# A change to a kernel

A Trainium2 kernel in Tile for eight cores. Each change is traced through the code before it is run; then its result is given, and at the end why.

## The inputs

From the reference program:

~~~python
kernel_name = 'mk_xattn_ffn_d1_seqx_r8_828e6c'
~~~

The reference program's inputs, by name, type and shape, before any split over the cores:

~~~text
x: bfloat16 [64, 128, 128]
ctx_768: bfloat16 [64, 77, 96]
L0_xattn_q_w: bfloat16 [128, 128]
L0_xattn_q_b: bfloat16 [128]
L0_xattn_kv_w: bfloat16 [96, 256]
L0_xattn_kv_b: bfloat16 [256]
L0_xattn_proj_w: bfloat16 [128, 128]
L0_xattn_proj_b: bfloat16 [128]
L0_ffn_gamma: bfloat16 [128]
L0_ffn_beta: bfloat16 [128]
L0_ffn_router_w: bfloat16 [8, 128]
L0_ffn_W1: bfloat16 [8, 128, 512]
L0_ffn_W2: bfloat16 [8, 512, 128]
~~~

## The kernel

This version passes the check below.

~~~python
import numpy as np
import ml_dtypes
from concourse import mybir, bass
from concourse.libnrt import PhysicalAddress, logical_to_physical_core_id
from concourse.kernels.custom_comms.operand import get_peer_info
SH = ("core_a", "core_b", "hbm")
def input_shard_spec():
    return {"x": (SH, None, None), "ctx_768": (SH, None, None)}
def route_to_rank0(arm, rank):
    base = arm.logical - arm.logical % 8
    src, dst = (PhysicalAddress.from_phys(logical_to_physical_core_id(base + r, arm.node_id_4, trn_type="TRN2"),
                                          node_id=arm.node_id_4) for r in (rank, 0))
    return get_peer_info(src, dst)
def kernel(tc, ins, outs):
    nc = tc.nc
    bf = mybir.dt.bfloat16
    f32 = mybir.dt.float32
    AF = mybir.ActivationFunctionType
    OP = mybir.AluOpType
    AX = mybir.AxisListType
    x, ctx = ins["x"], ins["ctx_768"]
    out = outs[0]
    B, N, D, M, C, H, E, F = 8, 128, 128, 77, 96, 16, 8, 512
    scale = 8.0 ** -0.5
    mk_d = nc.inline_tensor(np.eye(128).astype(ml_dtypes.bfloat16))
    mf_d = nc.inline_tensor(np.eye(128, dtype=np.float32))
    from contextlib import ExitStack
    with ExitStack() as st:
        cp = st.enter_context(tc.sbuf_pool(name="cp", bufs=1))
        wk = st.enter_context(tc.sbuf_pool(name="wk", bufs=2))
        ps = st.enter_context(tc.psum_pool(name="ps", bufs=1))
        ET = mybir.EngineType
        st.enter_context(tc.manual_schedule(engines={ET.PE, ET.Activation, ET.DVE, ET.Pool, ET.SP}))
        def pA(name):
            return ps.tile([128, 2, 512], f32, name=name, tag="A", bufs=3)
        def pS(name, tag, dt=f32):
            return ps.tile([128, 512 if dt == f32 else 1024], dt, name=name, tag=tag, bufs=1)
        xs = cp.tile([128, B, D], bf, name="xs")
        cs = cp.tile([M, B, C], bf, name="cs")
        qw = cp.tile([D, D], bf, name="qw")
        kvw = cp.tile([C + 1, 2 * D], bf, name="kvw")
        cols = cp.tile([128, 3], bf, name="cols")
        idb = cp.tile([128, 128], bf, name="idb")[:]
        idf = cp.tile([128, 128], f32, name="idf")[:]
        qbr = cp.tile([1, D], bf, name="qbr")
        pb = cp.tile([128, D], bf, name="pb")
        pw = cp.tile([D, D], bf, name="pw")
        rw = cp.tile([E, D], bf, name="rw")
        w1 = cp.tile([D, E, F], bf, name="w1")
        w2 = cp.tile([128, E, 4, D], bf, name="w2")
        xr = x[:, :, :].rearrange("b n d -> n b d")
        cr = ctx[:, :, :].rearrange("b m c -> m b c")
        w1r = ins["L0_ffn_W1"][:, :, :].rearrange("e d f -> d e f")
        w2r = ins["L0_ffn_W2"][:, :, :].rearrange("e (c f) d -> f e c d", f=128)
        nc.sync.dma_start(out=xs[:, 0:1], in_=xr[:, 0:1])
        nc.scalar.dma_start(out=cs[:, 0:2], in_=cr[:, 0:2])
        nc.sync.dma_start(out=idb, in_=mk_d[:, :])
        nc.scalar.dma_start(out=kvw[0:C], in_=ins["L0_xattn_kv_w"][:, :])
        nc.sync.dma_start(out=qw[:], in_=ins["L0_xattn_q_w"][:, :])
        nc.gpsimd.dma_start(out=kvw[C:C + 1], in_=ins["L0_xattn_kv_b"][:].unsqueeze(0))
        nc.sync.dma_start(out=xs[:, 1:2], in_=xr[:, 1:2])
        nc.sync.dma_start(out=cs[:, 2:8], in_=cr[:, 2:8])
        nc.sync.dma_start(out=xs[:, 2:4], in_=xr[:, 2:4])
        nc.gpsimd.dma_start(out=qbr[:], in_=ins["L0_xattn_q_b"][:].unsqueeze(0))
        nc.sync.dma_start(out=xs[:, 4:8], in_=xr[:, 4:8])
        nc.sync.dma_start(out=idf, in_=mf_d[:, :])
        nc.sync.dma_start(out=pw[:], in_=ins["L0_xattn_proj_w"][:, :])
        nc.sync.dma_start(out=pb[:], in_=ins["L0_xattn_proj_b"][:].unsqueeze(0).to_broadcast([128, D]))
        nc.sync.dma_start(out=cols[:, 1:2], in_=ins["L0_ffn_gamma"][:].unsqueeze(1))
        nc.sync.dma_start(out=cols[:, 2:3], in_=ins["L0_ffn_beta"][:].unsqueeze(1))
        nc.sync.dma_start(out=rw[:], in_=ins["L0_ffn_router_w"][:, :])
        for e0 in range(0, E, 4):
            nc.sync.dma_start(out=w1[:, e0:e0 + 4], in_=w1r[:, e0:e0 + 4])
            for e in range(e0, e0 + 4):
                nc.sync.dma_start(out=w2[:, e], in_=w2r[:, e])
        every = nc.dram_tensor("every", [8, B, N, D], bf)
        zt = cp.tile([128, 1, 1024], bf, name="zt")
        nc.gpsimd.memset(zt[:], 0.0)
        nc.sync.dma_start(out=every[:, :, :, :].flatten().rearrange("(p c f) -> p c f", p=128, f=1024),
                          in_=zt[:].to_broadcast([128, 8, 1024]))
        nh = cp.tile([128, 8], f32, name="nh")
        nc.gpsimd.memset(nh[:], -0.5)
        dummy = cp.tile([128, 1], f32, name="dummy")
        nc.scalar.activation(dummy[:], nh[:, 0:1], AF.Exp)
        mx = cp.tile([128, 3, 2, 4, 2, 16], bf, name="mx")
        qwp = cp.tile([D, 2, 4, 2, 16], bf, name="qwp")
        qbp = cp.tile([1, 2, 4, 2, 16], bf, name="qbp")
        one = cp.tile([1, 1], bf, name="one")
        ctxT = cp.tile([C + 1, B * M], bf, name="ctxT")
        v9 = cp.tile([M, B, H, 9], bf, name="v9")
        qbs = cp.tile([128, 2], f32, name="qbs")
        colf = cp.tile([128, 2], f32, name="colf")
        gam, bet = colf[:, 0:1], colf[:, 1:2]
        rwT = cp.tile([D, E], bf, name="rwT")
        xb = cp.tile([128, B, D], f32, name="xb")
        st1 = cp.tile([128, B, 6], f32, name="st1")
        mv1 = cp.tile([128, B, 2], f32, name="mv1")
        r1 = cp.tile([128, B], f32, name="r1")
        xn = cp.tile([128, B, D], bf, name="xn")
        xnT = cp.tile([D, B * N], bf, name="xnT")
        qT = cp.tile([128, 2, B * N], bf, name="qT")
        kb = cp.tile([128, B, 4, M], bf, name="kb")
        kwm = cp.tile([C + 1, 4, D], bf, name="kwm")
        nc.vector.memset(kwm[:], 0.0)
        for j in range(2):
            nc.vector.memset(kwm[C:C + 1].rearrange("c (s j) (g k) -> c s j g k", j=2, k=32)[:, :, j, :, 16 * j + 8], 1.0)
        nc.vector.memset(ctxT[C:C + 1, :], 1.0)
        nc.vector.memset(qwp[:], 0.0)
        nc.vector.memset(qbp[:], 0.0)
        nc.vector.memset(one[:], 1.0)
        nc.vector.memset(v9[:, :, :, 8:9], 1.0)
        nc.vector.memset(mx[:], 0.0)
        def q_pad(dst, src, eng):
            for k in range(2):
                eng.tensor_copy(dst[:, k, :, :, 0:8], src[:].rearrange("d (g s j k) -> d s g j k", g=4, s=2, j=2)[:, k])
        def kwm_build():
            for j in range(4):
                src = kvw[:, 0:D].rearrange("c (g k) -> c g k", g=4)[:, :, 8 * j:8 * j + 8]
                dst = kwm[:, j].rearrange("c (g k) -> c g k", g=4)[:, :, 16 * (j % 2):16 * (j % 2) + 8]
                nc.scalar.copy(dst, src)
        def ln_stats(b0, b1):
            for b in range(b0, b1):
                nc.vector.bn_stats(st1[:, b], xs[:, b])
            for b in range(b0, b1):
                nc.vector.bn_aggr(mv1[:, b], st1[:, b])
            nc.vector.tensor_scalar(r1[:, b0:b1], mv1[:, b0:b1, 1], 1e-5, None, op0=OP.add)
            nc.gpsimd.tensor_tensor(r1[:, b0:b1], r1[:, b0:b1], nh[:, 0:b1 - b0], op=OP.pow)
        def ln_apply(b0, b1, eng):
            for b in range(b0, b1):
                eng.tensor_scalar(xn[:, b], xs[:, b], mv1[:, b, 0:1], r1[:, b:b + 1], op0=OP.subtract, op1=OP.mult)
        def q_t(b0, b1, tag):
            tp = pS("tp", tag, bf)
            for b in range(b0, b1):
                nc.tensor.transpose(tp[:, (b - b0) * 128:(b - b0 + 1) * 128], xn[:, b], idb)
            nc.scalar.copy(xnT[:, b0 * 128:b1 * 128], tp[:, 0:(b1 - b0) * 128])
        def q_bias(tag):
            qbt = pS("qbt", tag)
            for k in range(2):
                nc.tensor.matmul(qbt[:, k:k + 1], lhsT=qbp[:, k].rearrange("o g j k -> o (g j k)"), rhs=one[:], start=True, stop=True)
            nc.vector.tensor_scalar(qbs[:], qbt[:, 0:2], scale, None, op0=OP.mult)
        def q_mm(b0, b1, tag):
            w = (b1 - b0) * 128
            if tag == "A":
                o = [pA("qp")[:, 0, 0:w], pS("qp", "M")[:, 0:w]]
            else:
                t = pS("qp", tag)
                o = [t[:, k * w:(k + 1) * w] for k in range(2)]
            for k in range(2):
                nc.tensor.matmul(o[k], lhsT=qwp[:, k].rearrange("d g j k -> d (g j k)"), rhs=xnT[:, b0 * 128:b1 * 128], start=True, stop=True)
            for k in range(2):
                dst = qT[:, k, b0 * 128:b1 * 128]
                if tag == "A" and k == 1:
                    nc.vector.tensor_scalar(dst, o[k], scale, qbs[:, k:k + 1], op0=OP.mult, op1=OP.add)
                else:
                    nc.scalar.activation(dst, o[k], AF.Identity, bias=qbs[:, k:k + 1], scale=scale)
        def c_t(b0, b1, tag, copy):
            ctp = pS("ctp", tag, bf)
            for b in range(b0, b1):
                nc.tensor.transpose(ctp[0:C, (b - b0) * 78:(b - b0) * 78 + M], cs[:, b], idb[0:M, 0:M])
            copy(ctxT[0:C, b0 * M:b1 * M].rearrange("c (b m) -> c b m", m=M),
                 ctp[0:C, 0:78 * (b1 - b0)].rearrange("c (b m) -> c b m", m=78)[:, :, 0:M])
        def k_mm(b0, b1, copy, js):
            w = (b1 - b0) * M
            for j0 in js:
                kp = pA("kp")
                for j in range(2):
                    nc.tensor.matmul(kp[:, j, 0:w], lhsT=kwm[:, j0 + j], rhs=ctxT[:, b0 * M:b1 * M], start=True, stop=True)
                copy(kb[:, b0:b1, j0:j0 + 2].rearrange("p b j m -> p j b m"), kp[:, :, 0:w].rearrange("p j (b m) -> p j b m", m=M))
        def k_mm1(b0, b1, j, tag, copy):
            w = (b1 - b0) * M
            kp = pS("kp1", tag)
            nc.tensor.matmul(kp[:, 0:w], lhsT=kwm[:, j], rhs=ctxT[:, b0 * M:b1 * M], start=True, stop=True)
            copy(kb[:, b0:b1, j], kp[:, 0:w].rearrange("p (b m) -> p b m", m=M))
        def v_mm(b0, b1, tag, with_rw=False):
            vp = pS("vp", tag)
            if with_rw:
                nc.tensor.matmul(vp[:, 384:384 + E], lhsT=rw[:], rhs=idb[0:E, 0:E], start=True, stop=True)
            for b in range(b0, b1):
                nc.tensor.matmul(vp[0:M, (b - b0) * 128:(b - b0 + 1) * 128], lhsT=ctxT[:, b * M:(b + 1) * M],
                                 rhs=kvw[:, D:2 * D], start=True, stop=True)
            nc.scalar.copy(v9[:, b0:b1, :, 0:8], vp[0:M, 0:(b1 - b0) * 128].rearrange("m (b h d) -> m b h d", h=H, d=8))
            if with_rw:
                nc.scalar.copy(rwT[:], vp[:, 384:384 + E])
        x1 = cp.tile([128, B, D], f32, name="x1")
        st2 = cp.tile([128, B, 6], f32, name="st2")
        mv2 = cp.tile([128, B, 2], f32, name="mv2")
        va = cp.tile([128, 4, 2, 2], f32, name="va")
        ra = cp.tile([128, 4, 2, 2], f32, name="ra")
        zs = cp.tile([128, B, D], f32, name="zs")
        mr = cp.tile([128, 4, 2], f32, name="mr")
        res = cp.tile([128, B, D], f32, name="res")
        nbf = cp.tile([D, B * N], bf, name="nbf")
        lg = cp.tile([128, B, E], f32, name="lg")
        S_of, nm_of, P_of, O_of, on_of, ot_of, nf_of = {}, {}, {}, {}, {}, {}, {}
        def s_mm(b, u):
            S = pA("S")
            S_of[b, u] = S
            for k in range(2):
                for gg in range(2):
                    g = 2 * u + gg
                    nc.tensor.matmul(S[:, gg, k * 2 * M:(k + 1) * 2 * M], lhsT=qT[32 * g:32 * g + 32, k, b * 128:(b + 1) * 128],
                                     rhs=kb[32 * g:32 * g + 32, b, 2 * k:2 * k + 2].rearrange("p j m -> p (j m)"), start=True, stop=True)
        def s_max(b, u):
            S = S_of[b, u]
            nc.vector.tensor_reduce(mx[:, b % 3, :, 2 * u:2 * u + 2, :, 8].rearrange("p s g j -> p g s j"), S[:, :, 0:4 * M].rearrange("p g (s j m) -> p g s j m", s=2, m=M),
                                    op=OP.max, axis=AX.X, negate=True)
        def nm_t(b):
            S = S_of[b, 1]
            for k in range(2):
                nc.tensor.matmul(S[:, k, 320:448], lhsT=mx[:, b % 3, k].rearrange("p g j k -> p (g j k)"), rhs=idb,
                                 start=True, stop=True)
        def nm_add(b):
            qa = wk.tile([128, 2, 128], bf, name="qa")
            nc.vector.tensor_tensor(qa[:], S_of[b, 1][:, :, 320:448], qT[:, :, b * 128:(b + 1) * 128], op=OP.add)
            nm_of[b] = qa
        def t_mm(b, u):
            T = pA("T")
            qa = nm_of[b]
            for j in range(4):
                for gg in range(2):
                    g = 2 * u + gg
                    nc.tensor.matmul(T[0:M, gg, j * 128:(j + 1) * 128], lhsT=kb[32 * g:32 * g + 32, b, j],
                                     rhs=qa[32 * g:32 * g + 32, j // 2], start=True, stop=True)
            P = wk.tile([M, 2, 512], bf, name="P", bufs=3)
            nc.scalar.activation(P[:], T[0:M], AF.Exp)
            P_of[b, u] = P
        def pv(b, u):
            if b % 2 == 0 and u == 0:
                O_of[b // 2] = pS("O", "O")
            O, P = O_of[b // 2], P_of[b, u]
            for gg in range(2):
                for j in range(4):
                    h = (2 * u + gg) * 4 + j
                    c0 = (b % 2) * 144 + h * 9
                    nc.tensor.matmul(O[:, c0:c0 + 9], lhsT=P[:, gg, j * 128:(j + 1) * 128], rhs=v9[:, b, h],
                                     start=True, stop=True)
        def norm(p):
            Ov = O_of[p][:, 0:288].rearrange("p (h d) -> p h d", d=9)
            rec = wk.tile([128, 2 * H, 1], f32, name="rec")
            nc.vector.reciprocal(rec[:], Ov[:, :, 8:9])
            on = wk.tile([128, 2 * H, 8], bf, name="on")
            nc.vector.tensor_tensor(on[:], Ov[:, :, 0:8], rec[:].to_broadcast([128, 2 * H, 8]), op=OP.mult)
            on_of[p] = on
        def o_t(p, z_of=None, tag="M", defer=False):
            tl = pS("otp", tag)
            if z_of is not None:
                z_mm(z_of, tl, 256)
            on = on_of[p][:].rearrange("p h d -> p (h d)")
            for i in range(2):
                nc.tensor.matmul(tl[:, i * 128:(i + 1) * 128], lhsT=on[:, i * 128:(i + 1) * 128], rhs=idb, start=True, stop=True)
            if z_of is not None:
                z_out(z_of, tl, 256)
            ot = wk.tile([128, 256], bf, name="ot")
            ot_of[p] = ot
            copy = lambda: (nc.scalar.copy if p < 2 else nc.vector.tensor_copy)(ot[:], tl[:, 0:256])
            if defer:
                return copy
            copy()
        def proj(p, z_of=None):
            pr = slice(2 * p, 2 * p + 2)
            pp = pS("pp", "M")
            if z_of is not None:
                z_mm(z_of, pp, 256)
            for i in range(2):
                nc.tensor.matmul(pp[:, i * 128:(i + 1) * 128], lhsT=ot_of[p][:, i * 128:(i + 1) * 128], rhs=pw[:], start=True, stop=True)
            nc.vector.tensor_tensor(x1[:, pr], pp[:, 0:256].rearrange("p (b d) -> p b d", d=D), xb[:, pr], op=OP.add)
            return pp
        def stat2(p):
            for b in (2 * p, 2 * p + 1):
                nc.vector.bn_stats(st2[:, b], x1[:, b])
        def stat2b(p):
            pr = slice(2 * p, 2 * p + 2)
            return [lambda b=b: nc.vector.bn_aggr(mv2[:, b], st2[:, b]) for b in (2 * p, 2 * p + 1)] + [
                lambda: nc.vector.tensor_scalar(va[:, p, :, 0], mv2[:, pr, 1], 1e-5, None, op0=OP.add),
                lambda: nc.vector.tensor_scalar(va[:, p, :, 1], mv2[:, pr, 1], 1.0 + 1e-5, 1e-10, op0=OP.mult, op1=OP.add)]
        def rstd2(p, aggr=True):
            pr = slice(2 * p, 2 * p + 2)
            if aggr:
                for f in stat2b(p):
                    f()
            nc.gpsimd.tensor_tensor(ra[:, p].rearrange("p b k -> p (b k)"), va[:, p].rearrange("p b k -> p (b k)"), nh[:, 0:4], op=OP.pow)
            if p < 1:
                zscale(p, nc.gpsimd)
        def resid(p):
            pr = slice(2 * p, 2 * p + 2)
            nc.gpsimd.tensor_tensor(mr[:, p], mv2[:, pr, 0], ra[:, p, :, 0], op=OP.mult)
            nc.gpsimd.tensor_scalar(ra[:, p, :, 0], ra[:, p, :, 0], 1.0, None, op0=OP.add)
            for i in range(2):
                b = 2 * p + i
                nc.gpsimd.tensor_scalar(res[:, b], x1[:, b], ra[:, p, i, 0:1], mr[:, p, i:i + 1], op0=OP.mult, op1=OP.subtract)
        def zscale(p, eng=nc.vector):
            for i in range(2):
                b = 2 * p + i
                eng.tensor_scalar(zs[:, b], x1[:, b], mv2[:, b, 0:1], ra[:, p, i, 1:2], op0=OP.subtract, op1=OP.mult)
        def z_mm(p, tl, c0):
            for i in range(2):
                nc.tensor.transpose(tl[:, c0 + i * 128:c0 + (i + 1) * 128], zs[:, 2 * p + i], idf)
        def z_out(p, tl, c0):
            nf = wk.tile([128, 256], f32, name="nf")
            if p < 1:
                nc.scalar.activation(nf[:], tl[:, c0:c0 + 256], AF.Identity, bias=bet, scale=gam)
                nc.gpsimd.tensor_copy(nbf[:, 0:256], nf[:])
            else:
                nc.vector.tensor_scalar(nf[:], tl[:, c0:c0 + 256], gam, bet, op0=OP.mult, op1=OP.add)
            hi = nbf[:, p * 256:(p + 1) * 256]
            if p > 0:
                nc.vector.tensor_copy(hi, nf[:])
            lo = wk.tile([128, 256], bf, name="lo")
            (nc.vector if p == 3 else nc.gpsimd).tensor_tensor(lo[:], nf[:], hi, op=OP.subtract)
            lo_of[p] = lo
        lo_of = {}
        m8 = cp.tile([128, B, 8], f32, name="m8")
        def logit(p0, p1, z_of=None, tag="M"):
            tl = pS("lp", tag)
            if z_of is not None:
                z_mm(z_of, tl, 256)
            n = 2 * (p1 - p0)
            for i in range(n):
                o = tl[:, i * E:(i + 1) * E]
                b = 2 * p0 + i
                nc.tensor.matmul(o, lhsT=nbf[:, b * 128:(b + 1) * 128], rhs=rwT[:], start=True, stop=False)
                nc.tensor.matmul(o, lhsT=lo_of[b // 2][:, (i % 2) * 128:(i % 2 + 1) * 128], rhs=rwT[:], start=False, stop=True)
            nc.vector.tensor_copy(lg[:, 2 * p0:2 * p1], tl[:, 0:n * E].rearrange("p (b e) -> p b e", e=E))
            for b in range(2 * p0, 2 * p1):
                nc.vector.max(m8[:, b], lg[:, b])
            if z_of is not None:
                z_out(z_of, tl, 256)
        le = cp.tile([128, B, E], f32, name="le")
        lt = cp.tile([128, 4, E], f32, name="lt")
        sm = cp.tile([128, B, 1], f32, name="sm")
        sel = cp.tile([128, B, E], f32, name="sel")
        wd = cp.tile([128, B, E], f32, name="wd")
        def router_e(g):
            q = slice(4 * g, 4 * g + 4)
            nc.vector.tensor_tensor(le[:, q], lg[:, q], m8[:, q, 0:1].to_broadcast([128, 4, E]), op=OP.subtract)
            nc.scalar.activation(le[:, q], le[:, q], AF.Tanh, scale=0.5 / 1.5)
        def router_w(g):
            q = slice(4 * g, 4 * g + 4)
            bc = lambda t: t.to_broadcast([128, 4, E])
            return [
                lambda: nc.vector.tensor_scalar(lt[:], le[:, q], -1.0, 1.0, op0=OP.mult, op1=OP.add),
                lambda: nc.vector.tensor_tensor(sel[:, q], lg[:, q], bc(m8[:, q, 1:2]), op=OP.is_ge),
                lambda: nc.vector.reciprocal(lt[:], lt[:]),
                lambda: nc.vector.scalar_tensor_tensor(le[:, q], le[:, q], 1.0, lt[:], op0=OP.add, op1=OP.mult),
                lambda: nc.vector.tensor_reduce(sm[:, q], le[:, q], op=OP.add, axis=AX.X),
                lambda: nc.vector.tensor_tensor(sel[:, q], sel[:, q], le[:, q], op=OP.mult),
                lambda: nc.vector.reciprocal(sm[:, q], sm[:, q]),
                lambda: nc.vector.tensor_tensor(wd[:, q], sel[:, q], bc(sm[:, q]), op=OP.mult),
            ]
        def weave(steps, others, every_n=2):
            others = list(others)
            for i, step in enumerate(steps):
                step()
                if others and i % every_n == every_n - 1:
                    others.pop(0)()
            for o in others:
                o()
        yb = cp.tile([128, B, D], bf, name="yb")
        hs_of = {}
        groups = [(0, 4), (4, 7), (7, 8)]
        def mm1(g, e, c2s=(0, 1)):
            b0, b1 = groups[g]
            w = (b1 - b0) * 128
            if 0 in c2s:
                hs_of[g, e] = wk.tile([128, 4, 512], bf, name="hs", bufs=6)
            hs = hs_of[g, e]
            rhs = nbf[:, b0 * 128:b1 * 128]
            if w == 128:
                hp = pA("hp")
                for c in range(4):
                    nc.tensor.matmul(hp[:, 0, c * 128:(c + 1) * 128], lhsT=w1[:, e, c * 128:(c + 1) * 128], rhs=rhs, start=True, stop=True)
                nc.scalar.activation(hs[:, :, 0:128], hp[:, 0].rearrange("p (c n) -> p c n", c=4), AF.Silu)
                return
            for c2 in c2s:
                hp = pA("hp")
                for c in range(2):
                    nc.tensor.matmul(hp[:, c, 0:w], lhsT=w1[:, e, (2 * c2 + c) * 128:(2 * c2 + c + 1) * 128], rhs=rhs, start=True, stop=True)
                nc.scalar.activation(hs[:, 2 * c2:2 * c2 + 2, 0:w], hp[:, :, 0:w], AF.Silu)
        hps = []
        def mm1_first(p, cs=(0, 1, 2, 3)):
            if p == 0:
                hps.append(pA("hp"))
                if len(cs) == 4:
                    hps.append(pA("hp"))
            for c in cs:
                nc.tensor.matmul(hps[c // 2][:, c % 2, p * 256:(p + 1) * 256], lhsT=w1[:, 0, c * 128:(c + 1) * 128],
                                 rhs=nbf[:, p * 256:(p + 1) * 256], start=True, stop=True)
            if p == 1:
                hs_of[0, 0] = wk.tile([128, 4, 512], bf, name="hs", bufs=6)
                for c2 in range(2):
                    nc.scalar.activation(hs_of[0, 0][:, 2 * c2:2 * c2 + 2], hps[c2][:], AF.Silu)
        def mm2(g, e, tag=None, defer=False):
            b0, b1 = groups[g]
            hs = hs_of[g, e]
            yp = pA("yp")[:, 0] if tag == "A" else pS("yp", tag or "MO"[e % 2])
            adds = []
            for t in range(b1 - b0):
                for c in range(4):
                    nc.tensor.matmul(yp[:, t * 128:(t + 1) * 128], lhsT=hs[:, c, t * 128:(t + 1) * 128], rhs=w2[:, e, c],
                                     start=(c == 0), stop=(c == 3))
            for t in range(b1 - b0):
                b = b0 + t
                y, w = yp[:, t * 128:(t + 1) * 128], wd[:, b, e:e + 1]
                def add(b=b, y=y, w=w):
                    nc.vector.scalar_tensor_tensor(res[:, b] if e < E - 1 else yb[:, b], y, w, res[:, b], op0=OP.mult, op1=OP.add)
                adds.append(add)
            if defer:
                return adds
            for add in adds:
                add()
        ov = out[:, :, :].rearrange("(r b) n d -> r b (n d)", r=8)
        def finish(k, b0, b1):
            dst = every[:, b0:b1]
            for arm in tc.SwitchCoreId([ET.Pool, ET.SP], n=256):
                rank = arm.logical % 8
                if rank == 0:
                    for b in range(b0, b1):
                        nc.sync.dma_start(out=out[b], in_=yb[:, b])
                    if k == 0:
                        cc.wait_entry_barrier(synchronizes=[every[:, :, :, :]])
                    inc = sum(route_to_rank0(arm, r).peer_dma_mask.bit_count() for r in range(1, 8)) * (b1 - b0)
                    cc.wait_inc(cc.sems[k], inc, acquire=[dst])
                    for b in range(b0, b1):
                        nc.sync.dma_start(out=ov[1:8, b], in_=every[1:8, b].rearrange("r n d -> r (n d)"))
                    continue
                peer = route_to_rank0(arm, rank)
                for b in range(b0, b1):
                    cc.remote_dma(every[rank, b], yb[:, b], remote_sem=cc.sems[k], pid=peer.peer_pid,
                                  routing_id=peer.peer_routing_id, dma_engine_mask=peer.peer_dma_mask)
        V, S, G = nc.vector.tensor_copy, nc.scalar.copy, nc.gpsimd
        ln_stats(0, 1)
        kwm_build()
        c_t(0, 2, "O", V)
        ln_apply(0, 1, nc.vector)
        q_pad(qwp, qw, nc.vector)
        q_pad(qbp, qbr, G)
        ln_stats(1, 2)
        k_mm(0, 2, V, (0,))
        q_t(0, 1, "M")
        k_mm(0, 2, S, (2,))
        q_bias("O")
        q_mm(0, 1, "A")
        c_t(2, 8, "O", S)
        ln_apply(1, 2, nc.vector)
        ln_stats(2, 4)
        ln_apply(2, 4, G)
        s_mm(0, 0)
        s_mm(0, 1)
        q_t(1, 2, "M")
        s_max(0, 0)
        s_max(0, 1)
        q_mm(1, 2, "M")
        v_mm(0, 2, "O")
        k_mm(2, 8, S, (0,))
        nm_t(0)
        nm_add(0)
        k_mm1(2, 8, 2, "O", S)
        s_mm(1, 0)
        q_t(2, 4, "M")
        s_max(1, 0)
        G.tensor_copy(colf[:], cols[:, 1:3])
        for b in range(6):
            odd = b % 2 == 1
            t_mm(b, 0)
            s_mm(b + 1, 1)
            if b == 0:
                q_mm(2, 4, "M")
            if b > 0:
                pv(b - 1, 1)
            s_max(b + 1, 1)
            if b == 0:
                k_mm1(2, 8, 3, "O", V)
            if b == 1:
                v_mm(5, 8, "M", True)
                ln_stats(6, 8)
                ln_apply(6, 8, G)
                G.tensor_tensor(xb[:], xs[:], pb[:].unsqueeze(1).to_broadcast([128, B, D]), op=OP.add)
            if b == 2:
                q_mm(4, 6, "M")
            if b == 4:
                q_mm(6, 8, "M")
            if not odd and b >= 2:
                norm(b // 2 - 1)
            if odd and b >= 3:
                proj((b - 3) // 2)
                stat2((b - 3) // 2)
            t_mm(b, 1)
            nm_t(b + 1)
            nm_add(b + 1)
            if b == 0:
                ln_stats(4, 6)
                ln_apply(4, 6, G)
            if b == 4:
                rstd2(0)
            s_mm(b + 2, 0)
            pv(b, 0)
            if b == 5:
                rstd2(1)
            s_max(b + 2, 0)
            if b == 0:
                v_mm(2, 5, "M")
            if b == 1:
                q_t(4, 6, "M")
            if b == 2 or b == 4:
                o_t(b // 2 - 1)
            if b == 3:
                q_t(6, 8, "M")
            if b == 5:
                tl = pS("ztp", "M")
                z_mm(0, tl, 0)
                z_out(0, tl, 0)
        t_mm(6, 0)
        s_mm(7, 1)
        pv(5, 1)
        s_max(7, 1)
        zscale(1)
        t_mm(6, 1)
        resid(0)
        nm_t(7)
        nm_add(7)
        mm1_first(0, (0, 1))
        norm(2)
        t_mm(7, 0)
        tl = pS("ztp", "M")
        z_mm(1, tl, 0)
        t_mm(7, 1)
        z_out(1, tl, 0)
        resid(1)
        pv(6, 0)
        pv(6, 1)
        mm1_first(0, (2, 3))
        mm1_first(1)
        pv(7, 0)
        o_t(2)
        pv(7, 1)
        norm(3)
        logit(0, 2)
        router_e(0)
        mm1(0, 1, (0,))
        proj(2)
        stat2(2)
        mm1(0, 1, (1,))
        cc = st.enter_context(tc.collective(replica_groups=[list(range(8))], shared_outs=[every[:, :, :, :]], sems=3))
        oc = o_t(3, tag="O", defer=True)
        weave(router_w(0), stat2b(2) + [oc], 1)
        rstd2(2, False)
        resid(2)
        mm2(0, 0, "M")
        mm1(0, 2)
        zscale(2)
        mm2(0, 1, "O")
        mm1(0, 3)
        pp = proj(3, 2)
        z_out(2, pp, 256)
        stat2(3)
        rstd2(3)
        resid(3)
        mm1(0, 4)
        mm2(0, 2, "O")
        mm1(0, 5)
        mm2(0, 3, "M")
        zscale(3)
        mm1(0, 6)
        mm2(0, 4, "O")
        mm2(0, 5, "M")
        logit(2, 3, z_of=3, tag="O")
        mm1(0, 7)
        ya = mm2(0, 6, "M", True)
        mm1(1, 0, (0,))
        ya[0]()
        ya[1]()
        logit(3, 4, tag="O")
        router_e(1)
        ya[2]()
        ya[3]()
        mm1(1, 0, (1,))
        mm1(1, 1, (0,))
        weave(router_w(1), mm2(0, 7, "O", True))
        finish(0, 0, 4)
        for e in range(1, E):
            mm1(1, e, (1,) if e == 1 else (0, 1))
            mm2(1, e - 1)
            if e in (3, 6):
                mm1(2, e // 3 - 1)
        mm1(2, 2)
        mm2(1, 7)
        finish(1, 4, 7)
        for e in range(3, E):
            mm1(2, e)
            mm2(2, e - 3, "A" if e == 4 else None)
        for e in range(5, E):
            mm2(2, e, "A" if e > 5 else None)
        finish(2, 7, 8)
~~~

## The check

Each version is built for the chip and then run in the instruction-level simulator with its race detector on. The run must end, and the outputs must be finite and agree with the reference within bounds. A version can fail by a data race, a semaphore race, a deadlock, NaN or inf, wrong values, a read of memory that it has not written, or a refusal by the build. The simulator fills memory that was never written with NaN and refuses most reads of bytes that still belong to an earlier tile. Tile gives a tile its slot at its first write; tiles of one tag take their slots in the order in which the code first writes them, while other ready work may be reordered; a deadlock over slots is found when the kernel is built.

## Change 1, to the kernel above

~~~diff
--- before.py
+++ after.py
@@ -31,8 +31,10 @@
         ps = st.enter_context(tc.psum_pool(name="ps", bufs=1))
         ET = mybir.EngineType
         st.enter_context(tc.manual_schedule(engines={ET.PE, ET.Activation, ET.DVE, ET.Pool, ET.SP}))
+        a_slot = [0]
         def pA(name):
-            return ps.tile([128, 2, 512], f32, name=name, tag="A", bufs=3)
+            a_slot[0] = (a_slot[0] + 1) % 3
+            return ps.tile([128, 2, 512], f32, name=name, tag="A%d" % a_slot[0], bufs=1)
         def pS(name, tag, dt=f32):
             return ps.tile([128, 512 if dt == f32 else 1024], dt, name=name, tag=tag, bufs=1)
         xs = cp.tile([128, B, D], bf, name="xs")
@@ -379,9 +381,8 @@
         hps = []
         def mm1_first(p, cs=(0, 1, 2, 3)):
             if p == 0:
+                a_slot[0] += len(hps)
                 hps.append(pA("hp"))
-                if len(cs) == 4:
-                    hps.append(pA("hp"))
             for c in cs:
                 nc.tensor.matmul(hps[c // 2][:, c % 2, p * 256:(p + 1) * 256], lhsT=w1[:, 0, c * 128:(c + 1) * 128],
                                  rhs=nbf[:, p * 256:(p + 1) * 256], start=True, stop=True)
@@ -521,17 +522,17 @@
         mm1_first(0, (0, 1))
         norm(2)
         t_mm(7, 0)
+        t_mm(7, 1)
         tl = pS("ztp", "M")
         z_mm(1, tl, 0)
-        t_mm(7, 1)
         z_out(1, tl, 0)
         resid(1)
         pv(6, 0)
         pv(6, 1)
         mm1_first(0, (2, 3))
+        o_t(2)
         mm1_first(1)
         pv(7, 0)
-        o_t(2)
         pv(7, 1)
         norm(3)
         logit(0, 2)
~~~

### Trace

1. The diff, hunk by hunk.
 - `pA`: one tag "A" with `bufs=3` becomes tags "A0" to "A2" with `bufs=1`, chosen by the counter `a_slot`; the shape stays [128, 2, 512] f32.
 - `mm1_first`: at `p == 0` it adds `len(hps)` to `a_slot`, then takes one tile; the `len(cs) == 4` branch is gone.
 - Tail: `t_mm(7, 1)` moves ahead of `z_mm(1, tl, 0)` (PSUM tag M, PE order, pool tile P).
 - Tail: `o_t(2)` moves ahead of `mm1_first(1)` and `pv(7, 0)` (tag M, tiles `on`, `ot`).

2. Space. A tile is 2 × 512 × 4 = 4096 bytes, two banks. Three tags take 6 banks, and M and O take one each: 8 of the 8 banks the Trainium skill gives PSUM. No other call uses a literal tag "A": `q_mm` and `mm2` test it and call `pA`. Closed.

3. First trips. Call 1 makes the counter 1. `kp` js 0: #1, A1. `kp` js 2: #2, A2. `qp`: #3, A0. S(0,0): #4, A1. S(0,1): #5, A2. `kp` of `k_mm(2, 8, S, (0,))`: #6, A0. S(1,0): #7, A1. Each reuses the tile three calls back. #4 needs the V copy of #1 and #7 needs `s_max(0, 0)`; both are already emitted. #5 and #6 likewise follow the copies out of #2 and #3.

4. Does the loop ever take a slot whose last reader comes later? Each trip takes T(b,0), S(b+1,1), T(b,1), S(b+2,0). T(b,0) reuses S(b,1), last read by `nm_add(b)` in the preceding trip, or before the loop for b=0. S(b+1,1) reuses T(b-1,1), read by its Exp (for b=0 it reuses #6, already copied). T(b,1) reuses S(b+1,0), read by `s_max(b + 1, 0)`. S(b+2,0) reuses T(b,0), read by Exp. All readers precede. The late write of `nm_t(b + 1)` goes into S(b+1,1) and is followed by `nm_add(b + 1)` before that slot is taken again. Trips 0, 3 and 5 follow this one pattern.

5. Tail numbers. The loop uses #8 to #31. T(6,0) is #32, A2; S(7,1) #33, A0; T(6,1) #34, A1; first hp #35, A2; T(7,0) #36, A0, after `nm_add(7)`; T(7,1) #37, A1, after the Exp of T(6,1). At `mm1_first(0, (2, 3))` the counter is 1, `len(hps)` is 1, giving 2, and `pA` gives A0. That is T(7,0)'s slot, needing only its Exp. Without the skip it would be A2, still held by `hps[0]`, whose Silu is emitted later; the added line avoids that cycle.

6. Afterwards `mm1(0, 1, (0,))` takes A1, from T(7,1), and `(1,)` takes A2, from `hps[0]`, after the Silu in `mm1_first(1)`. A0 follows, after the second Silu. Later `hp` and `yp` tiles have their readers emitted at once, since every deferred `mm2` uses M or O.

7. Is `hps` still complete? Calls (0,1) and (2,3) each append one; no call with `p == 0` passes four. Halves 0:256 and 256:512 of both banks are written before Silu reads `hps[c2][:]`. Each matmul is a complete group, so clearing written-bits of the bank loses no partial sum.

8. Can the earlier `t_mm(7, 1)` lock ACT? P has 3 buffers: P(7,1) reuses P(6,0), read by `pv(6, 0)`, later on PE. Exp(7,1) therefore waits for PE to pass T(7,1), `z_mm(1)` and `pv(6, 0)`. `z_mm(1)` needs `zscale(1)` on DVE and the M slot freed by `z_out(0)`'s ACT read, which is ahead of Exp(7,1). `pv(6, 0)` needs P(6,0) and O freed by `norm(2)`. None needs anything behind Exp(7,1) on ACT; `z_out(1)` evacuates on DVE. No cycle.

9. The moved `o_t(2)`: `on_of[2]` comes from `norm(2)`, earlier. Its M tile waits for `z_out(1)`'s DVE read. The `p < 2` test sends the copy to DVE, ahead of `norm(3)`. `ot` has two buffers; the reused one was read by `proj(0)`. `hp` A0 before it on PE needs Exp(7,0), which precedes Exp(7,1). `mm1_first(1)` needs `nbf` from `z_out(1)`, also emitted earlier. The next M tile, in `logit(0, 2)`, follows the copy. Nothing depends on a later PE instruction.

10. No operand changes engine, dtype or address form, and the arithmetic is unchanged. `finish` and its semaphores are untouched. The riskiest access is the second `hp` tile; `a_slot[0] += len(hps)` places it on A0, freed by Exp(7,0). The forecast is a pass.

Verdict before the run: it passes the check (chance of passing: 93 in 100).

### Result

The version passed the check.

## Why change 1 passed

A near version deadlocked:

~~~text
concourse.bass_interp.DeadlockException: Deadlock detected!
Tile hp_831 (needed by I-832, InstMatmult from kernel.py::388) is waiting for a slot of tag 'A2' of pool 'ps' (bufs=1); all of that tag's slots are held by hp_773.
If the tiles on a line above must be live at the same time, raise bufs= for their tag or give some of them another tag.
Core 0, ins I-833, InstMatmult from kernel.py::388 deadlocked waiting for instruction I-832, InstMatmult from kernel.py::388 to start in instruction I-833
Core 0, ins I-835, InstMatmult from kernel.py::252 deadlocked waiting for instruction I-833, InstMatmult from kernel.py::388 to start in instruction I-835
[cut]
~~~

From that version to this one:

~~~diff
--- before.py
+++ after.py
@@ -382,7 +382,6 @@
         def mm1_first(p, cs=(0, 1, 2, 3)):
             if p == 0:
+                a_slot[0] += len(hps)
                 hps.append(pA("hp"))
-                if len(cs) == 4:
-                    hps.append(pA("hp"))
             for c in cs:
                 nc.tensor.matmul(hps[c // 2][:, c % 2, p * 256:(p + 1) * 256], lhsT=w1[:, 0, c * 128:(c + 1) * 128],
~~~

The easiest place to break is the second `hp` tile. With one slot per tag, a new tile's first write waits for the last reader of the tile before it in that tag, three `pA` calls back unless the counter skips, so that reader must not itself wait for anything behind the write. Two `hp` tiles must live together, because `mm1_first(1)` emits the Silu for both only after writing their second halves.

Calls before `mm1_first(0, (2, 3))` number 37: 7 before the loop, 24 in it, then T(6,0), S(7,1), T(6,1), the first `hp` (#35, A2), T(7,0) (#36, A0) and T(7,1) (#37, A1). Plain rotation would give the second `hp` A2 again. `a_slot[0] += len(hps)` adds 1, so it gets A0, which needs only T(7,0)'s Exp, already emitted.

The near version lacks that line, and its message names the pair: hp_831 waits for tag 'A2', held by hp_773. The Silu that would free hp_773 needs the `mm1_first(1)` matmuls, which the code emits after I-832 on the same engine. I-832 therefore never starts, and I-833 and I-835 wait behind it. The `len(cs) == 4` branch it still has is never taken, since both `p == 0` calls pass two indices.

The deciding rule, one slot per tag held until its readers finish while `manual_schedule` keeps PE in the order written, rests on the code's `bufs=1` and `manual_schedule`; the message shows which tile holds the slot.

On a chip. No chip run of this version is shown, and a pass in the simulator leaves that open.

The trace in hindsight. The forecast was right, and step 5 decided it: it recounted the calls to #37, found A0 with the added line and A2 without it, and the near run confirms that A2 is held by the first `hp`. The pass settles for the build and simulator the doubts in steps 8 and 9: neither the earlier `t_mm(7, 1)`, with P(7,1) waiting for `pv(6, 0)`, nor the earlier `o_t(2)` makes a cycle.

To carry over. When a rotating tag is split into single-slot tags, number the allocations by hand and check that each tile's predecessor in its slot has its last reader emitted earlier, above all where two tiles stay live across other allocations.
